# Key-value mixing, quantised feed-forward, grouped cross-attention and routed attention head

A Trainium2 kernel in raw Bass, and a series of changes to it. Each change is traced through the code, then its result is given.

The kernel works through `UNITS = B * G` attention units and overlaps each unit with preparation of the next unit and batch and with later weight groups. The tensor engine projects, transposes, scores and weighs in the eight PSUM banks. The scalar engine evacuates and exponentiates, the vector engine normalises and quantises, the GpSimd engine makes diagonals and output terms, and DMAs move weights and results. Each engine runs its own queue, and named semaphores order the queues; `dve_chain` orders dependent Vector instructions among themselves. After the unit loop a routed attention stage runs over the batches.

## The inputs

The reference program's inputs, by name, type and shape:

~~~text
x: float32 [4, 256, 256]
ctx_2048: float32 [4, 256, 256]
L0_xattn_w: float32 [256]
L0_xattn_u: float32 [256]
L0_ffn_kernel: float32 [256, 256]
L0_ffn_bias: float32 [256]
L1_xattn_ln_w: float32 [256]
L1_xattn_ln_b: float32 [256]
L1_xattn_wq: float32 [2048, 256]
L1_xattn_wq_scale: float32 []
L1_xattn_q_in_scale: float32 [256]
L1_xattn_wqx: float32 [2048, 256]
L1_xattn_wqx_scale: float32 []
L1_xattn_qx_in_scale: float32 [256]
L1_xattn_wk: float32 [1024, 256]
L1_xattn_wk_scale: float32 []
L1_xattn_k_in_scale: float32 [256]
L1_xattn_wv: float32 [1024, 256]
L1_xattn_wv_scale: float32 []
L1_xattn_v_in_scale: float32 [256]
L1_xattn_w_kv_x: float32 [2048, 256]
L1_xattn_qln_w: float32 [128]
L1_xattn_qln_b: float32 [128]
L1_xattn_kln_w: float32 [128]
L1_xattn_kln_b: float32 [128]
L1_xattn_qxln_w: float32 [128]
L1_xattn_qxln_b: float32 [128]
L1_xattn_kxln_w: float32 [128]
L1_xattn_kxln_b: float32 [128]
L1_xattn_wproj: float32 [256, 4096]
L1_xattn_proj_w_scale: float32 []
L1_xattn_proj_in_scale: float32 []
L1_xattn_proj_smooth: float32 [4096]
L1_ffn_conv_w: float32 [256, 2]
L1_ffn_Wq: float32 [256, 128]
L1_ffn_Wk: float32 [256, 128]
L1_ffn_Wv: float32 [256, 256]
L1_ffn_Wg: float32 [256, 256]
L1_ffn_router_w: float32 [16, 16, 2]
L1_ffn_Wout: float32 [256, 256]
~~~

## The kernel

This version passes the check below. Parts that the changes do not touch are left out, as marked.

~~~python
from contextlib import ExitStack
import math
import numpy as np
import concourse.bass as bass
from concourse import mybir
ALU = mybir.AluOpType
ACT = mybir.ActivationFunctionType
F32 = mybir.dt.float32
F32R = mybir.dt.float32r
BF16 = mybir.dt.bfloat16
U16 = mybir.dt.uint16
AX_X = mybir.AxisListType.X
RMAX = bass.bass_isa.ReduceOp.max
P = 128
EPS = 1e-5
ROUND = 1.5 * 2.0 ** 23
QMAX = 127.0
FP8_MAX = 448.0
PAD = 192
FP8_TINY = 2.0 ** -6
FP8_SHIFT = 1.5 * 2.0 ** 4
EXP_BITS = 0x7F80
NEG_INF = -1e38
class Chain:
    def __init__(self, engine, semaphore):
        self.engine, self.semaphore, self.count = engine, semaphore, 0
    def add(self, instruction):
        self.count += 1
        instruction.then_inc(self.semaphore, 1)
        return self.count
    def wait(self, count=None):
        self.engine.wait_ge(self.semaphore, self.count if count is None else count)
def build_program(nc, a, out):
    B, S, D = a["x"].shape
    NT, KT = S // P, D // P
    HEADS = a["L1_xattn_wq"].shape[0] // P
    G = a["L1_xattn_wk"].shape[0] // P
    HPG = HEADS // G
    UNITS = B * G
    CAT = a["L1_xattn_wproj"].shape[1]
    assert (NT, KT, HPG) == (2, 2, 2) and S == D == 256 and CAT == 2 * HEADS * P
    SCALE = 1.0 / math.sqrt(P)
# ... lines 43 to 46 left out
    with main:
        def sem(name):
            return main.enter_context(nc.semaphore(name))
        def sb(name, shape, dt=F32, stack=main):
            return stack.enter_context(nc.sbuf_tensor(name, shape, dt))
# ... lines 52 to 67 left out
        NROWS = sum(k for _, k in rows)
# ... lines 69 to 78 left out
        IN_SCALES = [f"L1_xattn_{n}_in_scale" for n in ("q", "qx", "k", "v")]
        early = ExitStack()
        def eb(name, shape, dt=F32):
            return sb(name, shape, dt, early)
        WQ = [eb(f"WQ{i}", [P, 2, KT, 6 * P], F32R) for i in range(2)]
        WC = eb("WC", [P, KT, G, 2 * P])
# ... lines 85 to 99 left out
        WP = eb("WP", [P, CAT // P, D], BF16)
# ... lines 101 to 106 left out
        QT = [eb(f"QT{i}", [P, 2, HPG * S]) for i in range(2)]
# ... lines 108 to 110 left out
        V = [eb(f"V{i}", [P, 2, NT, P + 4]) for i in range(2)]
# ... lines 112 to 121 left out
        def lb(name, shape, dt=F32):
            return sb(name, shape, dt, late)
# ... lines 124 to 154 left out
        smooth_dram = nc.dram_tensor("smooth_inverse", (CAT,), F32, kind="Internal").ap()
        wq_dram = nc.dram_tensor("wq_split", (G, P, 2 * KT * 6 * P), F32, kind="Internal").ap()
        bank = [main.enter_context(nc.psum_tensor(f"bank{i}", [P, 512], F32)) for i in range(8)]
        QB, SB, OB, XB = bank[0:4], bank[4:6], bank[6], bank[7]
# ... lines 159 to 161 left out
        OX, PX, QX = slot(0), slot(1), slot(2)
        Kk, A2, E2, No, Aw, Ew = (slot(i)[:, :, 0:S] for i in range(3, 9))
        Y = No
# ... lines 165 to 171 left out
        TURN_BANK = (QB[2], QB[3], QB[0])
        GUARD_BANK = (QB[2], QB[3])
        HEAD_BANK = (QB[1], QB[2], QB[3], SB[1], OB, SB[0])
# ... lines 175 to 181 left out
        names = (
# ... lines 183 to 189 left out
            "kT_done k_evac cT_done v_evac wkv_o_ready no_ready ew_ready diff_ready exp_ready ev_ready p_ready ap_ready "
            "den_ready y_ready yT_done x1_ready "
            "xq_ready xqT_done xqT_evac ffn_done ffn_read zT_done lnT_evac y4_ready xq4_ready "
            "qkv_done v_ready ss_ready rs_ready norm_done tr_done qt_evac hi_ready kxh_ready qxh_ready smax_done "
# ... lines 194 to 200 left out
        def ahead(u):
            b, g = divmod(u, G)
            b += 1 + (g + 1) // G
            return (b, (g + 1) % G) if b < B else None
# ... lines 205 to 211 left out
            def weights(g):
                i = g % 2
                if g >= 2:
                    sp.wait_ge(s["wT_done"], 4 * (g - 1))
                    sp.wait_ge(s["pT_done"], 2 * (g - 1))
                for w, r0, n, blk in (("wq", g * HPG * P, HPG, 0), ("wqx", g * HPG * P, HPG, 2), ("wk", g * P, 1, 4),
                                      ("wv", g * P, 1, 5), ("w_kv_x", g * P, 1, 6), ("w_kv_x", (G + g) * P, 1, 7)):
                    sp.dma_start(wst[i][:, blk:blk + n],
                                 a[f"L1_xattn_{w}"][r0:r0 + n * P, :].rearrange("(j p) d -> p j d", p=P)
                                 ).then_inc(s[f"wst{i}_loaded"], 16)
                for x in range(2):
                    c0 = (x * HEADS + g * HPG) * P
                    sp.dma_start(wpst[i][:, x], a["L1_xattn_wproj"][:, c0:c0 + HPG * P].rearrange("(o p) f -> p o f", p=P)
                                 ).then_inc(s[f"wp{i}_loaded"], 16)
# ... lines 226 to 278 left out
        def _(pe):
# ... lines 280 to 303 left out
            def turn_xq(b):
                pe.wait_ge(s["xq_ready"], b + 1)
                transposes(cols(XBb), [xqb[:, t, c * P:(c + 1) * P] for c in range(KT) for t in range(NT)], identb[:],
                           "xqT_done", (s["xqT_evac"], b + 1))
            def ffn(b):
                x_free()
                if b == 0:
                    pe.wait_ge(s["kq_ready"], 1)
                for t in range(NT):
                    for k in range(KT):
                        last = nc.tensor.matmul(XB[:, t * D:(t + 1) * D], xqT[:, k, t * P:(t + 1) * P], kq[:, k, :],
                                                start=k == 0, stop=k == KT - 1)
                last.then_inc(s["ffn_done"], 1)
                x_reader.append((s["ffn_read"], b + 1))
# ... lines 318 to 448 left out
            def scores(u, x, t):
                n = 4 * u + 2 * x + t
                o = SB[n % 2]
                if n >= 2:
                    pe.wait_ge(s["exp_done"], n - 1)
                if t == 0:
                    pe.wait_ge(s["qt_evac"], 4 * (u + 1))
                    pe.wait_ge(s["diag_ready"], 2 * u + x + 1)
                nc.tensor.matmul(o[:], KTt[u % 2][:, x, t * P:(t + 1) * P], QT[u % 2][:, x, :], start=True, stop=False)
                nc.tensor.matmul(o[:], onesb[:], diag[u % 2][:, x].rearrange("p a b -> p (a b)"), start=False, stop=True
                                 ).then_inc(s["st_done"], 1)
            def weigh(u, x, t):
                n = 4 * u + 2 * x + t
                if n:
                    pe.wait_ge(s["o_evac"], n)
                pe.wait_ge(s["exp_done"], 4 * u + 2 * x + 2)
                for h in range(HPG):
                    for k in range(NT):
                        last = nc.tensor.matmul(OB[:, h * (P + 2):h * (P + 2) + P + 1],
                                                Pt[:, x, k, h * S + t * P:h * S + (t + 1) * P], V[u % 2][:, x, k, 0:P + 1],
                                                start=k == 0, stop=k == NT - 1)
                last.then_inc(s["pv_done"], 1)
# ... lines 471 to 503 left out
            turn_xq(0)
            ffn(0)
            turn_z(0)
            pe.wait_ge(s["w_evac"], 14)
# ... lines 508 to 512 left out
            weights(1, (1,))
            guard(0, 0)
            weights(1, (2,))
            guard(0, 1)
            weights(1, (3,))
            project(1, 0)
            weights(1, (4, 5))
            def turn_inputs3(l):
                pe.wait_ge(s["h3_ready"], l + 1)
                pe.wait_ge(*(s["h3T_evac"], l) if l else (s["max_ready"], 4 * UNITS))
                for c in range(KT):
                    for t in range(NT):
                        last = nc.tensor.transpose(T3B[:, (c * NT + t) * P:(c * NT + t + 1) * P],
                                                   h3[:, l * NT + t, c * P:(c + 1) * P], ident[:])
                last.then_inc(s["h3T_done"], 1)
            def project3(l):
                if l == 0:
                    pe.wait_ge(s["w3_loaded"], 80)
                pe.wait_ge(s["silu_ready"], l + 1)
                for t in range(NT):
                    m = l * NT + t
                    if m >= 2:
                        pe.wait_ge(s["qkv3_evac"], 3 * (m - 2) + 2)
                    for o, c0, n in ((P3A[m % 2], 0, 2 * D), (P3B, 2 * D, D)):
                        if o is P3B and m:
                            pe.wait_ge(s["qkv3_evac"], 3 * m)
                        for k in range(KT):
                            last = nc.tensor.matmul(o[:, 0:n], cv[:, k, l, t * P:(t + 1) * P], W3[:, k, c0:c0 + n],
                                                    start=k == 0, stop=k == KT - 1)
                    last.then_inc(s["proj3_done"], 1)
            def turn_outputs3(l):
                pe.wait_ge(*(s["o_ready"], l + 1) if l < B - 1 else (s["last_o_ready"], 1))
                if l >= 2:
                    pe.wait_ge(s["oT_evac"], l - 1)
                for c in range(KT):
                    for t in range(NT):
                        last = nc.tensor.transpose(OT3B[l % 2][:, (c * NT + t) * P:(c * NT + t + 1) * P],
                                                   o3[:, l * NT + t, c * P:(c + 1) * P], ident[:])
                last.then_inc(s["oT_done"], 1)
            def project_out3(l):
                pe.wait_ge(s["oT_evac"], l + 1)
                if l >= 2:
                    pe.wait_ge(s["fin_ready"], l - 1)
                for t in range(NT):
                    for k in range(KT):
                        last = nc.tensor.matmul(OUT3B[l % 2][:, t * D:(t + 1) * D], oT[:, k, l, t * P:(t + 1) * P],
                                                Wo[:, k, :], start=k == 0, stop=k == KT - 1)
                last.then_inc(s["out_done"], 1)
            for u in range(UNITS - 1):
                b, g = divmod(u, G)
                nb, step = ahead(u) or (None, None)
                scores(u, 0, 0)
                if (u + 1) % G == 0:
                    project(u + 1, 0)
                project(u + 1, 1)
                if step == 1:
                    turn_context(nb)
                if step == 4:
                    turn_y(nb)
                if step == 5:
                    turn_xq(nb)
                scores(u, 0, 1)
                weights(u + 2, (0,))
                scores(u, 1, 0)
                if g == 1 and b:
                    project_out(b - 1, 1)
                weights(u + 2, (1,))
                weigh(u, 0, 0)
                if u >= 1 and not (g == 1 and b):
                    turn_outputs(u - 1)
                scores(u, 1, 1)
                weights(u + 2, (2,))
                if step == 5:
                    ffn(nb)
                weigh(u, 0, 1)
                if g == 1 and b:
                    turn_outputs(u - 1)
                weights(u + 2, (3,))
                turn(u + 1)
                weigh(u, 1, 0)
                weights(u + 2, (4,))
                guard(u + 1, 0)
                weights(u + 2, (5,))
                weigh(u, 1, 1)
                if (u + 2) % G and u + 2 < UNITS:
                    project(u + 2, 0)
                if step == 0:
                    turn_h(nb)
                if step == 6:
                    turn_z(nb)
                guard(u + 1, 1)
                if g == 0 and u:
                    project_out(b - 1, 0)
            u = UNITS - 1
            turn_inputs3(0)
            scores(u, 0, 0)
            turn_inputs3(1)
            scores(u, 0, 1)
            turn_inputs3(2)
            scores(u, 1, 0)
            weigh(u, 0, 0)
            scores(u, 1, 1)
            turn_outputs(u - 1)
            weigh(u, 0, 1)
            weigh(u, 1, 0)
            weigh(u, 1, 1)
            project3(0)
            project3(1)
            turn_outputs(u)
            project_out(B - 1, 0)
            project_out(B - 1, 1)
            project3(2)
            turn_inputs3(B - 1)
            project3(B - 1)
            x_free()
            for l in range(B):
                turn_outputs3(l)
                project_out3(l)
        @block.scalar
        def _(act):
            A = nc.scalar.activation
            def differences(b, *which):
                if 0 in which:
                    if b == 0:
                        act.wait_ge(s["vec_ready"], 1)
                    act.wait_ge(s["diff_ready"], 3 * b + 1)
                    for c in range(KT):
                        last = A(A2[:, c], A2[:, c], ACT.Exp, bias=vc("L0_xattn_w", c))
                    last.then_inc(s["exp_ready"], 1)
                if 1 in which:
                    act.wait_ge(s["diff_ready"], 3 * b + 2)
                    A(E2, E2, ACT.Exp).then_inc(s["exp_ready"], 1)
                if 2 in which:
                    act.wait_ge(s["diff_ready"], 3 * b + 3)
                    A(Aw, Aw, ACT.Exp).then_inc(s["exp_ready"], 1)
                if 3 in which:
                    act.wait_ge(s["ew_ready"], b + 1)
                    A(Ew, Ew, ACT.Exp).then_inc(s["exp_ready"], 1)
            def over_scales(b, ps):
                act.wait_ge(s["lnT_evac"], b + 1)
# ... lines 653 to 674 left out
            def weights(g, rounds, banks=None):
                for n in rounds if g < G else ():
                    o = banks[n] if banks else XB
                    x2 = o[:].rearrange("p (k c) -> p k c", k=KT)
                    if n < 3:
                        act.wait_ge(s["wT_done"], 4 * g + n + 1)
                        if g == 0 and n == 0:
                            act.wait_ge(s["insw_ready"], 1)
                        if g >= 2 and n == 0:
                            act.wait_ge(s["wq_stored"], 16 * (g - 1))
                        for p, c0, w in ((n, 2 * n * P, 2 * P),) if n < 2 else ((2, 4 * P, P), (3, 5 * P, P)):
                            for k in range(KT):
                                i0 = c0 - 2 * n * P
                                A(WQ[g % 2][:, 0, k, c0:c0 + w], x2[:, k, i0:i0 + w], ACT.Copy,
                                  scale=vc("in_weight", p * KT + k)).then_inc(s["w_evac"], 1)
                        continue
                    if n == 3:
                        act.wait_ge(s["wT_done"], 4 * g + 4)
                        d = WC[:, :, g, :]
                    else:
                        act.wait_ge(s["pT_done"], 2 * g + n - 3)
                        f = ((n - 4) * G + g) * HPG
                        d = WP[:, f:f + HPG, :]
                    A(d, x2, ACT.Copy).then_inc(s["w_evac"], 4 if n == 3 else 1)
# ... lines 699 to 731 left out
            def outputs(u):
                g = u % G
                act.wait_ge(s["cT2_done"], u + 1)
                if g == 0 and u:
                    act.wait_ge(s["proj_done"], u // G)
                A(catT[:].rearrange("p (x f) t -> p x f t", x=2)[:, :, g * HPG:(g + 1) * HPG, :].rearrange("p x f t -> p x (f t)"),
                  XBb.rearrange("p (x r) -> p x r", x=2), ACT.Copy).then_inc(s["catT_evac"], 1)
# ... lines 739 to 770 left out
            def projected3(m):
                act.wait_ge(s["proj3_done"], m + 1)
                A_, B_ = P3A[m % 2], P3B
# ... lines 774 to 786 left out
            for u in range(UNITS - 1):
                nb, step = ahead(u) or (None, None)
                exps(u, 0, 0)
                if step == 7:
                    over_scales(nb, (0, 1))
                if (u + 1) % G == 0:
                    squares(u + 1, 0)
# ... lines 794 to 796 left out
                if step == 1:
                    turned_context(nb)
                if step == 5:
                    turned_xq(nb)
                exps(u, 0, 1)
                weights(u + 2, (0,))
# ... lines 803 to 808 left out
                if step == 1:
                    differences(nb, 0, 1)
                if step == 7:
                    over_scales(nb, (2, 3))
                weights(u + 2, (3,))
                evacuate(u + 1)
                weights(u + 2, (4, 5))
                if step == 1:
                    differences(nb, 2, 3)
                if (u + 2) % G and u + 2 < UNITS:
                    squares(u + 2, 0)
                    values(u + 2, 0)
                if step == 0:
                    turned_h(nb)
                if step == 6:
                    turned_z(nb)
            u = UNITS - 1
            turned3(0)
# ... lines 827 to 864 left out
        def _(pool):
# ... lines 866 to 903 left out
            def output_terms(b):
# ... lines 905 to 909 left out
                if b:
                    chain.wait(chain.count - 1)
                    gp.tensor_tensor(E2, E2, Ew, ALU.add).then_inc(s["den_ready"], 1)
                chain.wait()
                gp.tensor_tensor(A2, Aw, PX[:, :, 0:S], ALU.mult).then_inc(s["ap_ready"], 1)
# ... lines 915 to 960 left out
            for u in range(UNITS):
                nb, step = ahead(u) or (None, None)
                diagonals(u, 0)
                if (u + 1) % G and u + 1 < UNITS:
                    powers(u + 1, 0)
                diagonals(u, 1)
                if step == 2:
                    weighted_values(nb)
                if (u + 1) % G == 0 and u + 1 < UNITS:
                    powers(u + 1, 0)
                if u + 1 < UNITS:
                    powers(u + 1, 1)
                if step == 0:
                    norm(nb, 0)
                if step == 1:
                    differences(nb)
                if step == 2:
                    output_terms(nb)
                if step == 4:
                    norm(nb, 1)
                if step == 6:
                    norm(nb, 2)
                if u == UNITS - 2:
                    power3(0, B - 1, 1)
# ... lines 985 to 1019 left out
            power3(B - 1, B, 2)
            rotate3(2)
            rotate3(B - 1)
            for l in range(B - 1):
                gate3(l)
        @block.vector
        def _(dve):
            v = nc.vector
            ch = Chain(dve, s["dve_chain"])
            def link(ins):
                ch.add(ins)
                ch.wait()
            def ln_stats(b, n, eps_mul, eps_add):
                for t in range(NT):
                    ch.add(v.bn_stats(lnst[:, t, :], xs[:, b, t, :]))
                ch.wait()
                for t in range(NT):
                    ch.add(v.bn_aggr(lnm[:, n, t, :], lnst[:, t, :]))
                ch.wait()
                v.tensor_scalar(lnv[:, n, :], lnm[:, n, :, 1], eps_mul, eps_add, ALU.mult, ALU.add).then_inc(s["ln_var"], 1)
            def ln_apply(b, n, done):
                dve.wait_ge(s["ln_rstd"], 3 * b + n + 1)
                for t in range(NT):
                    last = v.tensor_scalar(hb[:, t, :], xs[:, b, t, :], lnm[:, n, t, 0:1], lnr[:, n, t:t + 1],
                                           ALU.subtract, ALU.mult)
                    if t < NT - 1:
                        ch.add(last)
                last.then_inc(s[done], 1)
            def scale_of(amax, scale, inverse):
                link(v.tensor_scalar(inverse, amax, 0.0, None, ALU.is_equal))
                link(v.scalar_tensor_tensor(out=scale, in0=amax, scalar=1.0 / QMAX, in1=inverse, op0=ALU.mult, op1=ALU.add))
                link(v.reciprocal(inverse, scale))
            def early(b, step):
                if step == 0:
                    dve.wait_ge(*((s["x_loaded"], 16) if b == 0 else (s["x_rest_loaded"], 16 * (B - 1))))
                    ln_stats(b, 0, 1.0, EPS)
                if step == 1:
                    dve.wait_ge(s["k_evac"], b + 1)
                    for c in range(KT):
                        last = v.tensor_tensor_scan(OX[:, c, 1:S + 1], vc("L0_xattn_w", c).to_broadcast([P, S]), Kk[:, c, :],
                                                    NEG_INF, ALU.add, ALU.max)
                        if c < KT - 1:
                            ch.add(last)
                    last.then_inc(s["wkv_o_ready"], 1)
                    ch.wait()
                    dve.wait_ge(s["wkv_o_ready"], b + 1)
                    for c in range(KT):
                        last = v.scalar_tensor_tensor(out=No[:, c], in0=Kk[:, c], scalar=vc("L0_xattn_u", c),
                                                      in1=OX[:, c, 0:S], op0=ALU.add, op1=ALU.max)
                        if c < KT - 1:
                            ch.add(last)
                    last.then_inc(s["no_ready"], 1)
                if step == 2:
                    dve.wait_ge(s["exp_ready"], 4 * b + 2)
                    for c in range(KT):
                        ch.add(v.tensor_tensor_scan(QX[:, c, 1:S + 1], A2[:, c], E2[:, c], 0.0, ALU.mult, ALU.add))
                    if b == 0:
                        denominator()
                    dve.wait_ge(s["ev_ready"], b + 1)
                    for c in range(KT):
                        last = v.tensor_tensor_scan(PX[:, c, 1:S + 1], A2[:, c], No[:, c], 0.0, ALU.mult, ALU.add)
                        if c < KT - 1:
                            ch.add(last)
                    last.then_inc(s["p_ready"], 1)
                if step == 3:
                    if b:
                        dve.wait_ge(s["den_ready"], b)
                        ch.add(v.reciprocal(E2[:, 0], E2[:, 0]))
                    dve.wait_ge(s["ap_ready"], b + 1)
                    ch.add(v.tensor_tensor(A2, A2, No, ALU.add))
                if step == 4:
                    dve.wait_ge(s["yT_done"], b + 1)
                    v.tensor_tensor(xs[:, b], xs[:, b], X2, ALU.add).then_inc(s["x1_ready"], 1)
                    dve.wait_ge(s["x1_ready"], b + 1)
                    ln_stats(b, 1, 1.0, EPS)
                if step == 6:
                    for t in range(NT):
                        ch.add(v.scalar_tensor_tensor(out=xs[:, b, t, :], in0=hb[:, t, :], scalar=fq[:, 4, t:t + 1],
                                                      in1=xs[:, b, t, :], op0=ALU.mult, op1=ALU.add))
                    ch.wait()
                    ln_stats(b, 2, 1.0 + EPS, EPS * EPS)
                if step == 7:
                    fp8(b, (0, 1))
            def middle(b, step):
                if step == 0:
                    ln_apply(b, 0, "h_ready")
                if step == 1:
                    dve.wait_ge(s["no_ready"], b + 1)
                    for c in range(KT):
                        last = v.scalar_tensor_tensor(out=Ew[:, c], in0=Kk[:, c], scalar=vc("L0_xattn_u", c),
                                                      in1=No[:, c], op0=ALU.add, op1=ALU.subtract)
                        if c < KT - 1:
                            ch.add(last)
                    last.then_inc(s["ew_ready"], 1)
                if step == 4:
                    ln_apply(b, 1, "h1_ready")
                if step == 5:
                    dve.wait_ge(s["ffn_done"], b + 1)
                    if b == 0:
                        dve.wait_ge(s["skb_ready"], 1)
                    for t in range(NT):
                        last = v.scalar_tensor_tensor(out=hb[:, t, :], in0=XB[:, t * D:(t + 1) * D], scalar=fq[:, 1, t:t + 1],
                                                      in1=skb[:], op0=ALU.mult, op1=ALU.mult)
                        if t < NT - 1:
                            ch.add(last)
                    last.then_inc(s["ffn_read"], 1)
                    dve.wait_ge(s["ffn_read"], b + 1)
                    link(v.tensor_tensor(hb, hb, bqb[:].unsqueeze(1).to_broadcast([P, NT, D]), ALU.add))
                if step == 6:
                    ln_apply(b, 2, "z_ready")
            def end(b, step):
                if step == 3:
                    ch.add(v.reciprocal(E2[:, 1], E2[:, 1]))
                    ch.wait()
                    v.tensor_tensor(Y, A2, E2, ALU.mult).then_inc(s["y_ready"], 1)
                if step == 4:
                    dve.wait_ge(s["h1_ready"], b + 1)
                    link(v.tensor_reduce(fq[:, 0, :], hb, AX_X, ALU.max, apply_absolute_value=True))
                    scale_of(fq[:, 0, :], fq[:, 1, :], fq[:, 2, :])
                    for t in range(NT):
                        ch.add(v.tensor_scalar(hb[:, t, :], hb[:, t, :], fq[:, 2, t:t + 1], ROUND, ALU.mult, ALU.add))
                    ch.wait()
                    v.tensor_scalar(xqb, hb, -ROUND, None, ALU.add).then_inc(s["xq_ready"], 1)
                if step == 5:
                    link(v.tensor_reduce(fq[:, 3, :], hb, AX_X, ALU.max))
                    link(v.tensor_scalar(fq[:, 3, :], fq[:, 3, :], 0.0, None, ALU.max))
                    scale_of(fq[:, 3, :], fq[:, 4, :], fq[:, 5, :])
                    for t in range(NT):
                        ch.add(v.tensor_scalar(hb[:, t, :], hb[:, t, :], 0.0, fq[:, 5, t:t + 1], ALU.max, ALU.mult))
                    ch.wait()
                    link(v.tensor_scalar(hb, hb, ROUND, -ROUND, ALU.add, ALU.add))
                if step == 7:
                    fp8(b, (2, 3))
# ... lines 1153 to 1229 left out
            def normalise(u, t):
                dve.wait_ge(s["rs_ready"], NT * u + t + 1)
                dve.wait_ge(s["v_ready"], NT * u + t + 1)
                if u:
                    dve.wait_ge(s["tr_done"], 3 * u)
                ch.add(v.tensor_tensor(Qn[:, t, 0:4, :], QB[2 * t][:].rearrange("p (h d) -> p h d", h=4),
                                       rs[:, t, 0:4].unsqueeze(2).to_broadcast([P, 4, P]), ALU.mult))
                v.tensor_tensor(Qn[:, t, 4:6, :], QB[2 * t + 1][:].rearrange("p (x j c) -> p x j c", x=2, j=2)[:, :, 0, :],
                                rs[:, t, 4:6].unsqueeze(2).to_broadcast([P, 2, P]), ALU.mult).then_inc(s["norm_done"], 1)
# ... lines 1239 to 1246 left out
            def maxima(u, x, t):
                dve.wait_ge(s["smax_done"], 4 * u + 2 * x + t + 1)
                if u >= 2 and x == 0 and t == 0:
                    dve.wait_ge(s["diag_ready"], 2 * (u - 1))
                v.tensor_reduce(nm[u % 2][:, x, :, t], GUARD_BANK[t][:].rearrange("p (h t) -> p h t", h=HPG), AX_X, ALU.max,
                                negate=True).then_inc(s["max_ready"], 1)
            def outputs(u, x, t):
                n = 4 * u + 2 * x + t
                if x == 0 and t == 0:
                    dve.wait_ge(s[f"ism{u % 2}_loaded"], 16 * (u // 2 + 1))
                    if u >= 2:
                        dve.wait_ge(s["cT2_done"], u - 1)
                dve.wait_ge(s["pv_done"], n + 1)
                c4 = Cb[u % 2][:].rearrange("p (t x h c) -> p t x h c", t=NT, x=2, h=HPG)
                link(v.reciprocal(ro[:, x, t, :], OB[:, 0:HPG * (P + 2)].rearrange("p (h c) -> p h c", h=HPG)[:, :, P]))
                for h in range(HPG):
                    last = v.scalar_tensor_tensor(out=c4[:, t, x, h, :], in0=OB[:, h * (P + 2):h * (P + 2) + P],
                                                  scalar=ro[:, x, t, h:h + 1], in1=ism[:, u % 2, x, h * P:(h + 1) * P],
                                                  op0=ALU.mult, op1=ALU.mult)
                    if h < HPG - 1:
                        ch.add(last)
                last.then_inc(s["o_evac"], 1)
            def quantise(u):
                c = Cb[u % 2]
                ch.wait()
                dve.wait_ge(s["o_evac"], 4 * (u + 1))
                link(v.tensor_scalar(c[:], c[:], FP8_MAX, -FP8_MAX, ALU.min, ALU.max))
                link(v.tensor_scalar(Ce[:].bitcast(U16), c[:].bitcast(U16), EXP_BITS, None, ALU.bitwise_and))
                link(v.tensor_scalar(Ce[:], Ce[:], FP8_TINY, FP8_SHIFT, ALU.max, ALU.mult))
                link(v.tensor_tensor(c[:], c[:], Ce[:], ALU.add))
                v.tensor_tensor(c[:], c[:], Ce[:], ALU.subtract).then_inc(s["cq_ready"], 1)
# ... lines 1278 to 1293 left out
            middle(0, 4)
            end(0, 4)
            quantised_bias()
            middle(0, 5)
            end(0, 5)
            early(0, 6)
            inverses()
            middle(0, 6)
            low_weights(0, (2,), HEAD_BANK)
            early(0, 7)
            end(0, 7)
            early(1, 0)
            middle(1, 0)
# ... lines 1307 to 1317 left out
            def stats3(l0, l1):
                dve.wait_ge(s["x3_ready"], l1)
                ms = range(l0 * NT, l1 * NT)
                for m in ms:
                    ch.add(v.bn_stats(st3[:, m, :], xs[:, m // NT, m % NT, :]))
                ch.wait()
                for m in ms:
                    ch.add(v.bn_aggr(mv3[:, m, :], st3[:, m, :]))
                ch.wait()
                v.tensor_scalar(ve3[:, l0 * NT:l1 * NT], mv3[:, l0 * NT:l1 * NT, 1], EPS, None, ALU.add).then_inc(s["ve3_ready"], 1)
            def normalise3(l0, l1, n):
                dve.wait_ge(s["pw3_ready"], n)
                for m in range(l0 * NT, l1 * NT):
                    last = v.tensor_scalar(h3[:, m, :], xs[:, m // NT, m % NT, :], mv3[:, m, 0:1], pw3[:, m:m + 1],
                                           ALU.subtract, ALU.mult)
                    if m % NT == NT - 1:
                        last.then_inc(s["h3_ready"], 1)
                    else:
                        ch.add(last)
            def convolve3(l):
                dve.wait_ge(s["h3T_evac"], l + 1)
                for c in range(KT):
                    now, before = vc(f"conv{c}", 1), vc(f"conv{c}", 0)
                    o = cv[:, c, l, :]
                    last = v.tensor_scalar(o, hT[:, c, l, :], now, None, ALU.mult)
                    if l:
                        link(last)
                        last = v.scalar_tensor_tensor(out=o, in0=hT[:, c, l - 1, :], scalar=before, in1=o, op0=ALU.mult,
                                                      op1=ALU.add)
                    if c < KT - 1:
                        ch.add(last)
                last.then_inc(s["conv_ready"], 1)
            def route3(l):
                dve.wait_ge(s["qkv3_evac"], 3 * NT * (l + 1))
                bt = big[:, 0:NT * D]
                link(v.tensor_tensor(bt.rearrange("p (m d) -> p m d", m=NT), rows3(v3, l),
                                     rwd[:].unsqueeze(1).to_broadcast([P, NT, D]), ALU.mult))
                link(v.tensor_reduce(dl[:, l], bt.rearrange("p (n d) -> p n d", d=DV3), AX_X, ALU.add))
                v.scalar_tensor_tensor(out=cf[:, l], in0=dl[:, l], scalar=-1.0, in1=dl[:, l], op0=ALU.mult, op1=ALU.max
                                       ).then_inc(s["dl_ready"], 1)
                link(v.tensor_scalar(sel[:, l], dl[:, l], 0.0, None, ALU.is_ge))
            def attend3(l):
                m = l + 1
                dve.wait_ge(s["rotated"], l + 1)
                q = rows3(qkr, l)[:, :, 0, :].unsqueeze(1).to_broadcast([P, m, NT, H3 * DK3])
                k = qkr[:, 0:m * NT, 1, :].rearrange("p (m t) c -> p m t c", m=m)
                pr = big[:, 0:m * NT * H3 * DK3]
                ch.add(v.tensor_tensor(pr.rearrange("p (m t c) -> p m t c", m=m, t=NT), k, q, ALU.mult))
                link(v.tensor_tensor(same[:, 0:m, :], sel[:, 0:m, :], sel[:, l:l + 1, :].to_broadcast([P, m, n3]), ALU.is_equal))
                ch.add(v.tensor_reduce(lm[:, 0:m, :], pr.rearrange("p (m n d) -> p m n d", m=m, d=DK3), AX_X, ALU.add))
                link(v.tensor_reduce(cnt[:], same[:, 0:m, :].rearrange("p m n -> p n m"), AX_X, ALU.add))
                dve.wait_ge(s["th_done"], l + 1)
                ch.add(v.reciprocal(cnt[:], cnt[:]))
                ch.add(v.tensor_scalar(cf[:, l], cf[:, l], 0.5, 0.5, ALU.mult, ALU.add))
                link(v.tensor_tensor(lm[:, 0:m, :], lm[:, 0:m, :], same[:, 0:m, :], ALU.mult))
                link(v.scalar_tensor_tensor(out=cnt[:], in0=cnt[:], scalar=float(DK3) ** -0.5, in1=cf[:, l], op0=ALU.mult,
                                            op1=ALU.mult))
                link(v.tensor_tensor(lm[:, 0:m, :], lm[:, 0:m, :], cnt[:].unsqueeze(1).to_broadcast([P, m, n3]), ALU.mult))
                pv = big[:, 0:m * NT * D]
                link(v.tensor_tensor(pv.rearrange("p (q d) -> p q d", d=DV3),
                                     v3[:, 0:m * NT, :].rearrange("p m (h d) -> p (m h) d", d=DV3),
                                     lm[:, 0:m, :].rearrange("p m n -> p (m n)").unsqueeze(2).to_broadcast([P, m * n3, DV3]),
                                     ALU.mult))
                link(v.tensor_reduce(rows3(o3, l).rearrange("p t d -> p (t d)"), pv.rearrange("p (m e) -> p e m", m=m),
                                     AX_X, ALU.add))
            def centre3(l):
                link(v.tensor_reduce(m3[:, l], heads(o3, l), AX_X, ALU.add))
                link(v.tensor_scalar(m3[:, l], m3[:, l], 1.0 / DV3, None, ALU.mult))
                v.tensor_tensor(heads(o3, l), heads(o3, l), m3[:, l].unsqueeze(2).to_broadcast([P, n3, DV3]), ALU.subtract
                                ).then_inc(s["sq_ready"], 1)
            def variance3(l):
                dve.wait_ge(s["vs_ready"], l + 1)
                dve.wait_ge(s["sq_ready"], l + 1)
                link(v.tensor_reduce(m3[:, l], heads(bsq, l), AX_X, ALU.add))
                v.tensor_scalar(m3[:, l], m3[:, l], 1.0 / DV3, EPS, ALU.mult, ALU.add).then_inc(s["sd_ready"], 1)
            def gate3(l):
                dve.wait_ge(s["sd_done"], 2)
                link(v.reciprocal(r3[:, l], r3[:, l]))
                link(v.tensor_tensor(heads(o3, l), heads(o3, l), r3[:, l].unsqueeze(2).to_broadcast([P, n3, DV3]), ALU.mult))
                v.tensor_tensor(rows3(o3, l), rows3(o3, l), rows3(g3, l), ALU.mult).then_inc(s["last_o_ready"], 1)
            def finish3(l):
                dve.wait_ge(s["out_done"], l + 1)
                v.tensor_tensor(rows3(fin, l), OUT3B[l % 2][:].rearrange("p (t d) -> p t d", t=NT), xs[:, l],
                                ALU.add).then_inc(s["fin_ready"], 1)
            for u in range(UNITS - 1):
                b, g = divmod(u, G)
                nb, step = ahead(u) or (None, None)
                if (u + 1) % G:
                    normalise(u + 1, 0)
                if u:
                    quantise(u - 1)
                if nb:
                    early(nb, step)
                if (u + 1) % G == 0:
                    normalise(u + 1, 0)
                low_weights(u + 2, (0,))
                normalise(u + 1, 1)
                low_weights(u + 2, (1,))
                outputs(u, 0, 0)
                low_weights(u + 2, (2,))
                outputs(u, 0, 1)
                if g == 1 and b:
                    residual(b - 1)
                if nb:
                    middle(nb, step)
                halves(u + 1)
                outputs(u, 1, 0)
                maxima(u + 1, 0, 0)
                maxima(u + 1, 0, 1)
                outputs(u, 1, 1)
                if nb:
                    end(nb, step)
                if u == UNITS - 2:
                    stats3(0, B - 1)
                maxima(u + 1, 1, 0)
                maxima(u + 1, 1, 1)
                if u == UNITS - 2:
                    normalise3(0, B - 1, 1)
            u = UNITS - 1
            quantise(u - 1)
            convolve3(0)
            outputs(u, 0, 0)
            convolve3(1)
            outputs(u, 0, 1)
            convolve3(2)
            outputs(u, 1, 0)
            outputs(u, 1, 1)
            dve.wait_ge(s["rw_loaded"], 16)
            ch.add(v.tensor_tensor(rwd[:], rw[:, :, 0], rw[:, :, 1], ALU.subtract))
            quantise(u)
            route3(0)
            attend3(0)
            route3(1)
            centre3(0)
            attend3(1)
            variance3(0)
            residual(B - 1)
            stats3(B - 1, B)
            centre3(1)
            normalise3(B - 1, B, 2)
            variance3(1)
            route3(2)
            convolve3(B - 1)
            attend3(2)
            centre3(2)
            route3(B - 1)
            variance3(2)
            dve.wait_ge(s["sd_done"], 1)
            v.reciprocal(r3[:, 0:B - 1], r3[:, 0:B - 1]).then_inc(s["head_rstd_ready"], 1)
            attend3(B - 1)
            centre3(B - 1)
            finish3(0)
            variance3(B - 1)
            finish3(1)
            gate3(B - 1)
            finish3(2)
            finish3(B - 1)
_X = "L1_xattn_"
_INS = (["x", "ctx_2048", "L0_ffn_kernel", "L0_ffn_bias"] + [_X + n for n in ("wq", "wqx", "wk", "wv", "w_kv_x", "wproj", "proj_smooth")]
        + ["L1_ffn_" + n for n in ("Wq", "Wk", "Wv", "Wg", "router_w", "Wout")])
_VECTORS = (["L0_xattn_w", "L0_xattn_u"] + [_X + n for n in ("ln_w", "ln_b", "q_in_scale", "qx_in_scale", "k_in_scale", "v_in_scale")]
            + [f"{_X}{n}ln_{e}" for e in "wb" for n in ("q", "qx", "k", "kx")])
_SCALARS = [f"{_X}{n}_scale" for n in ("wq", "wqx", "wk", "wv", "proj_w", "proj_in")]
def kernel(**inputs):
    import numpy as _np
    import concourse.bacc as _bacc
    from concourse import mybir as _mybir
    from concourse.bass_utils import run_bass_kernel_spmd as _run
    nc = _bacc.Bacc("TRN2", target_bir_lowering=False, num_devices=1)
    arrays, args = {}, {}
    given = {name: _np.asarray(inputs[name]) for name in _INS}
    conv = _np.asarray(inputs["L1_ffn_conv_w"]).reshape(-1, P, 2).transpose(0, 2, 1).reshape(-1, P)
    given["rows"] = _np.concatenate([_np.asarray(inputs[name]).reshape(-1, P) for name in _VECTORS] + [conv])
    given["scalars"] = _np.concatenate([_np.asarray(inputs[name]).reshape(1) for name in _SCALARS])
    for name, x in given.items():
        x = _np.ascontiguousarray(x)
        arrays[f"in_{name}"] = x
        args[name] = nc.dram_tensor(f"in_{name}", x.shape, _mybir.dt.from_np(x.dtype), kind="ExternalInput").ap()
    shape = _np.shape(inputs["x"])
    out = nc.dram_tensor("out", shape, _mybir.dt.float32, kind="ExternalOutput").ap()
    build_program(nc, args, out)
    r = _run(nc, [arrays], core_ids=[0])
    return r.results[0]["out"]
~~~

## The check

Each version is built for the chip and then run in the instruction-level simulator with its race detector on. The run must end, and the outputs must be finite and agree with the reference within bounds. A version can fail by a data race (a PSUM bank conflict among them), a semaphore race, a deadlock, NaN or inf, wrong values, a read of memory that it has not written, or a refusal by the build. The simulator fills memory that was never written with NaN and refuses most reads of bytes that still belong to an earlier tile.

## Change 1, to the kernel above

~~~diff
--- before.py
+++ after.py
@@ -1425,12 +1425,13 @@
                 maxima(u + 1, 0, 0)
                 maxima(u + 1, 0, 1)
                 outputs(u, 1, 1)
-                if nb:
-                    end(nb, step)
+                quantise(u)
                 if u == UNITS - 2:
                     stats3(0, B - 1)
                 maxima(u + 1, 1, 0)
                 maxima(u + 1, 1, 1)
+                if nb:
+                    end(nb, step)
                 if u == UNITS - 2:
                     normalise3(0, B - 1, 1)
             u = UNITS - 1
~~~

The vector loop calls `quantise(u)` after `outputs(u, 1, 1)`, keeps the `quantise(u - 1)` calls at the top of the loop and after it, and moves `end(nb, step)` behind the last `maxima`. Two things are to be checked: whether `cq_ready` counts each unit once and `Cb` stays unwritten while its transposes read it, and whether `smax_done` never depends on what the moved `end` publishes.

In the kernel above `quantise` posts `cq_ready` once per unit, so u + 1 is the count that stands for a finished unit u. Here iteration u posts twice: `quantise(u - 1)` again, then `quantise(u)`. After iteration k's own call the count is 2k + 1, so the 6 that stands for unit 5 is reached in iteration 3, before unit 5 has outputs.

In iteration 6 the vector engine issues `normalise(7, 0)` and then `quantise(5)` a second time. It waits for its chain and for `o_evac` 24, not for `cT2_done`, and rewrites `Cb[1]` in place. The tensor engine reaches `turn_outputs(5)` in the same iteration, after `weigh(6, 0, 0)`, whose `o_evac` wait is also 24. `cq_ready` orders neither side, so transposes can read the shifted sums that stand in `Cb[1]` between `ALU.add` and `ALU.subtract`.

At the second place, `y_ready` and `xq_ready` serve `turn_y` and `turn_xq`, issued one iteration after `guard(u + 1, 1)`. The repeated `quantise(5)` is a data race on `Cb[1]`.

Verdict: it fails with a data race.

Result: the version failed with a data race.

~~~text
RaceCondition: Single-core race (core 0)
READ(Cb1) without proper synchronization with prior op WRITE(Cb1) which is DVE instruction #417, but this READ is only synchronized with DVE instructions through #410.
Prior Instruction I-8405 : DVE TensorTensor wait:S[dve_chain]>=262 out=[dt.bfloat16@Cb1_set:[[1024, 128], [1, 1024]]] in=[dt.bfloat16@Cb1_set:[[1024, 128], [1, 1024]], dt.bfloat16@Ce_set:[[1024, 128], [1, 1024]]] op=AluOpType.subtract  update:S[cq_ready]++1
Current Instruction I-1520 :  PE Matmult wait:S[lnT_evac]>=2 out=[dt.bfloat16@bank7_set:[[1024, 128], [1, 128]]] in=[dt.bfloat16@identb_set:[[128, 128], [1, 128]], dt.bfloat16@Cb1_set:[[1024, 128], [1, 128]]] start_tensor_calc=True stop_tensor_calc=True is_transpose=True tile_size=(128, 128) tile_position=(0, 0) 
~~~

## Change 2, to the kernel above

~~~diff
--- before.py
+++ after.py
@@ -1404,8 +1404,6 @@
                 nb, step = ahead(u) or (None, None)
                 if (u + 1) % G:
                     normalise(u + 1, 0)
-                if u:
-                    quantise(u - 1)
                 if nb:
                     early(nb, step)
                 if (u + 1) % G == 0:
@@ -1425,12 +1423,13 @@
                 maxima(u + 1, 0, 0)
                 maxima(u + 1, 0, 1)
                 outputs(u, 1, 1)
-                if nb:
-                    end(nb, step)
+                quantise(u)
                 if u == UNITS - 2:
                     stats3(0, B - 1)
                 maxima(u + 1, 1, 0)
                 maxima(u + 1, 1, 1)
+                if nb:
+                    end(nb, step)
                 if u == UNITS - 2:
                     normalise3(0, B - 1, 1)
             u = UNITS - 1
~~~

The loop's `quantise(u - 1)` becomes `quantise(u)` after `outputs(u, 1, 1)`, `end(nb, step)` moves behind the last `maxima`, and the `quantise(u - 1)` after the loop stays. Two things are to be checked: whether `smax_done` never depends on what the moved `end` publishes, and whether `cq_ready` counts each unit once, so that every `turn_outputs` reads a finished `Cb` that nothing is rewriting.

`maxima(u + 1, 1, 1)` waits for `smax_done` 4(u + 1) + 4, and the tensor engine issues `guard(u + 1, 1)` late in iteration u. The signals printed in `end` are `y_ready` at step 3 and `xq_ready` at step 4. Their readers `turn_y` and `turn_xq` are issued at steps 4 and 5, one iteration later, so these signals do not hold the guard back.

The loop posts `cq_ready` once for each of units 0 to UNITS - 2, which makes UNITS - 1. The call kept after it runs `quantise` on unit UNITS - 2 again, in place in `Cb[0]`, as B is 4 and UNITS even. On the tensor queue `turn_inputs3(2)` waits for `h3_ready` 3, from the end of `normalise3(0, B - 1, 1)`, directly ahead of that call; `weigh(u, 0, 0)` waits for older outputs. `turn_outputs(u - 1)` then finds its UNITS - 1 already met, and its transposes read `Cb[0]` with nothing ordering them against the rewrite: a data race.

The extra post also makes UNITS before unit UNITS - 1 is quantised, but that read comes later.

Verdict: it fails with a data race.

Result: the version failed with a data race.

~~~text
RaceCondition: Single-core race (core 0)
READ(Cb0) without proper synchronization with prior op WRITE(Cb0) which is DVE instruction #1235, but this READ is only synchronized with DVE instructions through #1230.
Prior Instruction I-10055 : DVE TensorTensor wait:S[dve_chain]>=714 out=[dt.bfloat16@Cb0_set:[[1024, 128], [1, 1024]]] in=[dt.bfloat16@Cb0_set:[[1024, 128], [1, 1024]], dt.bfloat16@Ce_set:[[1024, 128], [1, 1024]]] op=AluOpType.subtract  update:S[cq_ready]++1
Current Instruction I-4734 :  PE Matmult wait:S[catT_evac]>=30 out=[dt.bfloat16@bank7_set:[[1024, 128], [1, 128]]] in=[dt.bfloat16@identb_set:[[128, 128], [1, 128]], dt.bfloat16@Cb0_set:[[1024, 128], [1, 128]]] start_tensor_calc=True stop_tensor_calc=True is_transpose=True tile_size=(128, 128) tile_position=(0, 0) 
~~~

## Change 3, to the kernel above

~~~diff
--- before.py
+++ after.py
@@ -1404,8 +1404,6 @@
                 nb, step = ahead(u) or (None, None)
                 if (u + 1) % G:
                     normalise(u + 1, 0)
-                if u:
-                    quantise(u - 1)
                 if nb:
                     early(nb, step)
                 if (u + 1) % G == 0:
@@ -1425,6 +1423,7 @@
                 maxima(u + 1, 0, 0)
                 maxima(u + 1, 0, 1)
                 outputs(u, 1, 1)
+                quantise(u)
                 if nb:
                     end(nb, step)
                 if u == UNITS - 2:
@@ -1434,7 +1433,6 @@
                 if u == UNITS - 2:
                     normalise3(0, B - 1, 1)
             u = UNITS - 1
-            quantise(u - 1)
             convolve3(0)
             outputs(u, 0, 0)
             convolve3(1)
~~~

Each loop unit's `quantise` moves from the next unit's start, or from after the loop for the last one, to just after its own `outputs(u, 1, 1)`. Two things are to be checked: whether the chain and `o_evac` waits in `quantise(u)` cover every write of `Cb[u % 2]` by `outputs`, and whether each unit is quantised exactly once, so that `cq_ready` matches `turn_outputs`.

Each `outputs(u, x, t)` writes two heads of `Cb[u % 2]`: the first is added to the chain, the second posts `o_evac`. Four calls give four chain entries for these writes and bring `o_evac` to 4(u + 1). `quantise(u)` starts with `ch.wait()` and waits for exactly that count, so all eight writes have completed. The Trainium skill, under "VectorE: DVE Perf Modes", names a semaphore as one of the things that make such a same-engine read safe. Both waits are met by Vector instructions already issued, so the earlier position cannot block the `maxima` behind it.

The loop quantises units 0 to UNITS - 2, and the final call quantises UNITS - 1. `cq_ready` is u + 1 after unit u and UNITS at the end, as `turn_outputs` counts. `Cb[u % 2]` is rewritten only from `outputs(u + 2, 0, 0)`, which waits for `cT2_done` u + 1.

The shared `Ce` is safe as well. `turn_outputs(u)` waits for `cq_ready` and precedes `weigh(u + 1, 1, 1)` on the tensor queue, whose `pv_done` the outputs ahead of `quantise(u + 1)` wait for.

Verdict: it passes the check.

Result: the version passed the check.
